# A change to a kernel

A Trainium2 kernel in raw Bass. Each change is traced through the code before it is run; then its result is given, and at the end why.

## The inputs

From the reference program:

~~~python
kernel_name = 'mk_gnn_resnorm_d4_gnn_r32_b39a66'
~~~

The reference program's inputs, by name, type and shape:

~~~text
x: float32 [3125, 256]
src: int32 [53125]
dst: int32 [53125]
edge_attr_8: float32 [53125, 8]
edge_weight: float32 [53125]
L0_gnn_W: float32 [4, 64, 256]
L0_gnn_attn: float32 [4, 128]
L1_gnn_W_in: float32 [256, 256]
L1_gnn_b_in: float32 [256]
L1_gnn_W1: float32 [3, 256, 256]
L1_gnn_b1: float32 [3, 256]
L1_gnn_g1: float32 [3, 256]
L1_gnn_be1: float32 [3, 256]
L1_gnn_W2: float32 [3, 256, 256]
L1_gnn_b2: float32 [3, 256]
L1_gnn_g_out: float32 [3, 256]
L1_gnn_b_out: float32 [3, 256]
L2_gnn_W: float32 [256, 256]
L2_gnn_b: float32 [256]
L3_gnn_W: float32 [256, 256]
L3_gnn_b: float32 [256]
~~~

## The kernel

This version passes the check below. Parts that the changes do not touch are left out, as marked.

~~~python
import concourse.bass as bass
from concourse import mybir
from contextlib import ExitStack, contextmanager
F32 = mybir.dt.float32
I32 = mybir.dt.int32
BF16 = mybir.dt.bfloat16
U32 = mybir.dt.uint32
ALU = mybir.AluOpType
ACT = mybir.ActivationFunctionType
AX = mybir.AxisListType
P = 128
N = 3125
E = 53125
D = 256
H, OUT = 4, 64
LAYERS = 3
KC = D // P
# ... lines 18 to 23 left out
RING = 4
BPC = 4
BPI = RING * BPC
GROUP = 2 * P
SHIFT = GROUP.bit_length() - 1
BPG = GROUP // P
GPC = BPC // BPG
GPI = RING * GPC
# ... lines 32 to 37 left out
HW = OUT + 1
HZ = H * HW
AW = HZ + 1
PARTS = 3
ZW = AW + PARTS * H // 2
LROWS = P * EC + GROUP
AWAY = -1.0e6
NEG = -2.0 ** 100
SLOPE = 0.01
# ... lines 47 to 53 left out
AHEAD = 3
# ... lines 55 to 61 left out
class Chain:
    def __init__(self, engine, sem):
        self.engine, self.sem, self.n = engine, sem, 0
# ... lines 65 to 67 left out
    def wait(self):
        self.engine.wait_ge(self.sem, self.n)
    def step(self, instruction):
        self(instruction)
        self.wait()
def build(nc, A):
# ... lines 74 to 87 left out
    with ExitStack() as outer:
        def sb(name, shape, dt=F32, where=outer):
            return where.enter_context(nc.sbuf_tensor(name, shape, dt))
# ... lines 91 to 93 left out
        iota = sb("iota", [P, P])
# ... lines 95 to 149 left out
        before = sb("before", [P, P], F32, pre)
# ... lines 151 to 189 left out
        def positions(last, ahead, sizes, pos):
# ... lines 191 to 200 left out
            last.wait()
            last.step(nc.vector.tensor_copy(pos[:, :], pos_f[:, :]))
        def count_tiles(last, counts):
# ... lines 204 to 206 left out
            last.wait()
        with ExitStack() as ps, stage(
            "s_cleared", "s_edges", "s_const", "s_pool", "s_chain", "s_dve", "s_pe", "s_x", "s_attr",
        ) as ((s_cleared, s_edges, s_const, s_pool, s_chain, s_dve, s_pe, s_x, s_attr), block):
# ... lines 211 to 213 left out
            def _(sp):
                def load(name, to, first):
                    sp.dma_start(to[0:EFULL, :], A[name][first:EFULL * EC + first].rearrange("(p c) -> p c", c=EC)).then_inc(s_edges, 16)
                    sp.dma_start(to[EFULL:EFULL + 1, 0:ETAIL - first],
                                 A[name][EFULL * EC + first:E].rearrange("(p c) -> p c", p=1)).then_inc(s_edges, 16)
# ... lines 219 to 232 left out
            def _(pool):
                nc.gpsimd.memset(ident[:, :], 0.0).then_inc(s_pool, 1)
                nc.gpsimd.memset(before[:, :], 1.0).then_inc(s_pool, 1)
# ... lines 236 to 293 left out
        with ExitStack() as ps, stage("s_chain", "s_staged", "s_scat0", "s_scat1", "s_seen", "s_dve", "s_pe", "s_copied") as (
                (s_chain, s_staged, s_scat0, s_scat1, s_seen, s_dve, s_pe, s_copied), block):
            s_scat = (s_scat0, s_scat1)
            sums2 = ps.enter_context(nc.psum_tensor("sums2", [P, 2, 32], F32))
            rec_stage = sb("rec_stage", [P, 2, SU, REC], F32, ps)
            pos_stage = sb("pos_stage", [P, 2, SU], U32, ps)
            pos_dst = sb("pos_dst", [P, EC], U32, ps)
# ... lines 301 to 310 left out
            def _(dve):
                with dve.If(is_unordered(dve)):
# ... lines 313 to 316 left out
                    def copy(col, h):
                        nc.vector.tensor_scalar(rec_stage[:, h, :, :], rec_dst[:, bass.ds(col, SU), :], 1.0, None, ALU.mult).then_inc(s_staged, 1)
                        nc.vector.tensor_scalar(pos_stage[:, h, :], pos_dst[:, bass.ds(col, SU)], 1.0, None, ALU.mult).then_inc(s_staged, 1)
# ... lines 320 to 326 left out
            def _(pe):
                with pe.If(is_unordered(pe)):
                    pe.wait_ge(s_dve, 1)
                    nc.tensor.matmul(sums2[:, 0, 0:NT + 1], before[:, :], count_dst[:, :], start=True, stop=True)
                    nc.tensor.matmul(sums2[:, 1, 0:NT + 1], every[:, :], count_dst[:, :], start=True, stop=True).then_inc(s_pe, 1)
            @block.gpsimd
            def _(pool):
                with pool.If(is_unordered(pool)):
                    with pool.Fori(0, SITER) as it:
                        for h in range(2):
                            pool.wait_ge(s_staged, it * 4 + 2 * h + 2)
                            pool.sem_inc(s_seen, 1)
                            for j in range(SU):
                                pool.indirect_dma_start(list_dst_d, bass.IndirectOffsetOnAxis(ap=pos_stage[:, h, j:j + 1], axis=0),
# ... lines 341 to 343 left out
        def load_by_dst(engine, first, count, s_rows):
            with engine.Fori(0, count // 4) as i:
                for j in range(4):
                    g = i * 4 + (first + j)
                    row = engine.value_load(row_by_dst[0:1, bass.ds(g, 1)], min_val=0, max_val=E)
                    engine.dma_start(list_dst[:, bass.ds(g * BPG, BPG), :],
                                     list_dst_d[bass.ds(row, GROUP), :].rearrange("(p b) w -> p b w", p=P)).then_inc(s_rows, 16)
        def layer_norm(dve, last, act_sem, sqrt_sem):
            for t in range(NT):
                last(nc.vector.bn_stats(stats[:, t, :], x[:, t, :]))
            last.wait()
            for t in range(NT):
                last(nc.vector.bn_aggr(meanvar[:, t, :], stats[:, t, :]))
            last.wait()
# ... lines 358 to 360 left out
            for t in range(NT):
                last(nc.vector.tensor_scalar(x[:, t, :], x[:, t, :], meanvar[:, t, 0:1], rstd[:, t:t + 1],
                                             ALU.subtract, ALU.mult))
            last.wait()
        def to_feature_major(source, s_out):
            with ExitStack() as ps, stage("s_turned", "s_copied") as ((s_turned, s_copied), block):
                turned = [ps.enter_context(nc.psum_tensor(f"turned{i}_{s_out}", [P, 4 * P], F32)) for i in range(4)]
                units = [(k, t, min(4, NT - t)) for t in range(0, NT, 4) for k in range(KC)]
                @block.tensor
                def _(pe):
                    for n, (k, t0, nt) in enumerate(units):
                        if n >= 4:
                            pe.wait_ge(s_copied, n - 3)
                        for t in range(nt):
                            last = nc.tensor.transpose(turned[n % 4][:, t * P:(t + 1) * P],
# ... lines 376 to 378 left out
                def _(act):
                    for n, (k, t0, nt) in enumerate(units):
                        act.wait_ge(s_turned, n + 1)
                        nc.scalar.activation(xT[:, k, t0 * P:(t0 + nt) * P], turned[n % 4][:, 0:nt * P],
                                             ACT.Copy).then_inc(s_copied, 1)
        def project(tag, loads, width, finish, table, table_width):
            with ExitStack() as ps, stage("s_w", "s_prod", "s_fin", "s_stored") as ((s_w, s_prod, s_fin, s_stored), block):
                prod = [ps.enter_context(nc.psum_tensor(f"prod{i}_{tag}", [P, 512], F32)) for i in range(4)]
# ... lines 387 to 413 left out
        def aggregate(tag, edges, tile_of_group, weighted):
            BANKS = 8
            with ExitStack() as ps, stage("s_index", "s_seen", "s_gath0", "s_gath1", "s_gath2", "s_gath3", "s_select",
                                          "s_sum", "s_added") as (
                    (s_index, s_seen, *s_gath, s_select, s_sum, s_added), block):
                total = [ps.enter_context(nc.psum_tensor(f"total{i}_{tag}", [P, 512], F32)) for i in range(BANKS)]
                @block.scalar
                def _(act):
                    with act.Fori(0, ITER) as it:
                        for r in range(RING):
                            act.wait_ge(s_sum, it * GPI + (r + 1) * GPC)
                            nc.scalar.activation(slot_node[:, r, 0:BPC], edges[:, bass.ds(it * BPI + r * BPC, BPC), 0],
                                                 ACT.Copy).then_inc(s_index, 1)
                @block.gpsimd
                def _(pool):
                    with pool.Fori(0, ITER) as it:
                        for r in range(RING):
                            pool.wait_ge(s_index, it * RING + (r + 1))
                            pool.sem_inc(s_seen, 1)
                            for j in range(BPC):
                                pool.indirect_dma_start(gathered[:, r, j, 0:D], None, node_d,
                                                        bass.IndirectOffsetOnAxis(ap=slot_node[:, r, j:j + 1], axis=0)
                                                        ).then_inc(s_gath[r], 16)
                @block.tensor
                def _(pe):
                    pe.sem_inc(s_sum, GPI)
                    with pe.Fori(0, ITER) as it:
                        for r in range(RING):
                            pe.wait_ge(s_gath[r], it * (16 * BPC) + 16 * BPC)
                            pe.wait_ge(s_select, it * BPI + (r + 1) * BPC)
                            for g in range(r * GPC, (r + 1) * GPC):
                                pe.wait_ge(s_added, it * GPI + (g + 1 + GPI - BANKS))
                                for b in range(BPG):
                                    j = (g - r * GPC) * BPG + b
                                    last = nc.tensor.matmul(total[g % BANKS][:, 0:D], select[:, r, j, :], gathered[:, r, j, 0:D],
                                                            start=b == 0, stop=b == BPG - 1)
                                last.then_inc(s_sum, 1)
                @block.vector
                def _(dve):
                    def one_hots(it, r):
                        dve.wait_ge(s_sum, it * GPI + (r + 1) * GPC)
                        for j in range(BPC):
                            at = edges[:, bass.ds(it * BPI + (r * BPC + j), 1), :]
                            if weighted:
                                one = nc.vector.tensor_scalar(select[:, r, j, :], iota[:, :], at[:, 0, 1:2], at[:, 0, 2:3],
                                                              ALU.is_equal, ALU.mult)
                            else:
                                one = nc.vector.tensor_scalar(select[:, r, j, :], iota[:, :], at[:, 0, 1:2], None, ALU.is_equal)
                            one.then_inc(s_select, 1)
                    def add(it, r):
                        for g in range(r * GPC, (r + 1) * GPC):
                            group = it * GPI + g
                            t = dve.value_load(tile_of_group[0:1, bass.ds(group, 1)], min_val=0, max_val=TRASH)
                            dve.wait_ge(s_sum, group + (GPI + 1))
                            dve.wait_ge(s_added, group + GPI)
                            nc.vector.tensor_tensor(acc[:, bass.ds(t, 1), 0:D], total[g % BANKS][:, 0:D],
                                                    acc[:, bass.ds(t, 1), 0:D], ALU.add).then_inc(s_added, 1)
                    dve.sem_inc(s_added, GPI)
                    with dve.Fori(0, ITER) as it:
                        for r in range(RING):
                            one_hots(it, r)
                            if r:
                                add(it, r - 1)
                        add(it, RING - 1)
        first_table(nc, A, stage, locals())
        pre.close()
        gathered = sb("gathered", [P, RING, BPC, ZW])
        select = sb("select", [P, RING, BPC, P])
# ... lines 482 to 486 left out
        def h0_rows(t, prod):
            if t is None:
                return acc
            return nc.vector.tensor_tensor(acc[:, t, 0:D], prod[:, 0:D], brow[:, :], ALU.add)
# ... lines 491 to 510 left out
        def rows4(t, prod):
            if t is None:
                return acc
            return nc.vector.tensor_scalar(acc[:, t, 0:D], prod[:, 0:D], dinv[:, t:t + 1], None, ALU.mult)
# ... lines 515 to 523 left out
def residual_norm(nc, stage, v, tag, acc, how):
    x, brow, dinv, rstd, meanvar, eps, big = (v[n] for n in ("x", "brow", "dinv", "rstd", "meanvar", "eps", "big"))
    A = v["A"]
    with stage("s_chain", "s_bias", "s_var", "s_std", "s_pre", "s_tanh") as ((s_chain, s_bias, s_var, s_std, s_pre, s_tanh), block):
# ... lines 528 to 547 left out
        def _(dve):
# ... lines 549 to 551 left out
            if how is None:
                last.step(nc.vector.tensor_tensor(x[:, :, :], x[:, :, :], acc[:, 0:NT, 0:D], ALU.add))
            if how == "unit":
                for t in range(NT):
                    last(nc.vector.tensor_tensor(acc[:, t, 0:D], acc[:, t, 0:D], brow[:, :], ALU.add))
                last.wait()
                for t in range(NT):
                    last(nc.vector.tensor_scalar(acc[:, t, 0:D], acc[:, t, 0:D], 0.0, None, ALU.max))
                last.wait()
                last.step(nc.vector.tensor_tensor(big[:, 0:NT, 0:D], acc[:, 0:NT, 0:D], acc[:, 0:NT, 0:D], ALU.mult))
# ... lines 562 to 566 left out
                for t in range(NT):
                    last(nc.vector.scalar_tensor_tensor(x[:, t, :], acc[:, t, 0:D], rstd[:, t:t + 1], x[:, t, :],
                                                        ALU.mult, ALU.add))
                last.wait()
                dve.sem_inc(s_tanh, 1)
            if how == "tanh":
                for t in range(NT):
                    last(nc.vector.scalar_tensor_tensor(acc[:, t, 0:D], acc[:, t, 0:D], dinv[:, t:t + 1], brow[:, :],
                                                        ALU.mult, ALU.add))
                    last.wait()
                    dve.sem_inc(s_pre, 1)
                for t in range(NT):
                    dve.wait_ge(s_tanh, t + 1)
                    last(nc.vector.scalar_tensor_tensor(x[:, t, :], acc[:, t, 0:D], v["zero_mean"][:, 0:1], x[:, t, :],
                                                        ALU.add, ALU.add))
                last.wait()
            v["layer_norm"](dve, last, s_var, s_std)
def layer_mlp(nc, A, stage, v):
# ... lines 585 to 587 left out
    with ExitStack() as own:
        bstats = sb(f"bstats{l}", [P, KC, len(CHUNKS), 6], F32, own)
        bmv = sb(f"bmv{l}", [P, KC, 2], F32, own)
        scale = sb(f"bscale{l}", [P, KC], F32, own)
# ... lines 592 to 594 left out
        for m, (src, dst) in enumerate(((xT, hT), (hT, xT))):
            with ExitStack() as ps, stage("s_w", "s_prod", "s_out", "s_stat", "s_std", "s_chain", "s_coef", "s_vec") as (
                    (s_w, s_prod, s_out, s_stat, s_std, s_chain, s_coef, s_vec), block):
                prod = [ps.enter_context(nc.psum_tensor(f"mlp{l}{m}{i}", [P, NCOL], F32)) for i in range(4)]
# ... lines 599 to 618 left out
                def _(act):
                    act.wait_ge(s_vec, 16 * 3 * KC)
                    for u, (c, n, f) in enumerate(units):
                        act.wait_ge(s_prod, u + 1)
                        nc.scalar.activation(dst[:, f, c:c + n], prod[u % 4][:, 0:n], ACT.Identity,
                                             bias=column[:, 3 * m, f:f + 1]).then_inc(s_out, 1)
                    act.wait_ge(s_stat, 1)
                    nc.scalar.activation(scale[:, :], bmv[:, :, 1], ACT.Sqrt, bias=v["eps"][:, 0:1]).then_inc(s_std, 1)
                    act.wait_ge(s_coef, 1)
                    for f in range(KC):
                        nc.scalar.activation(dst[:, f, :], dst[:, f, :], ACT.Relu, bias=shift[:, f:f + 1], scale=scale[:, f:f + 1])
                @block.vector
                def _(dve):
# ... lines 632 to 637 left out
                    last.wait()
                    for f in range(KC):
                        last(nc.vector.bn_aggr(bmv[:, f, :], bstats[:, f, :, :]))
                    last.wait()
                    dve.sem_inc(s_stat, 1)
                    dve.wait_ge(s_std, 1)
                    last.step(nc.vector.reciprocal(scale[:, :], scale[:, :]))
                    last.step(nc.vector.tensor_tensor(scale[:, :], scale[:, :], column[:, 3 * m + 1, :], ALU.mult))
                    last.step(nc.vector.tensor_tensor(shift[:, :], bmv[:, :, 0], scale[:, :], ALU.mult))
                    last.step(nc.vector.tensor_tensor(shift[:, :], column[:, 3 * m + 2, :], shift[:, :], ALU.subtract))
                    dve.sem_inc(s_coef, 1)
        with ExitStack() as ps, stage("s_turned", "s_copied", "s_stored") as ((s_turned, s_copied, s_stored), block):
            turned = [ps.enter_context(nc.psum_tensor(f"back{l}{i}", [P, 2, D], F32)) for i in range(4)]
            units = [(t, min(2, NT - t)) for t in range(0, NT, 2)]
            @block.tensor
            def _(pe):
                for n, (t0, nt) in enumerate(units):
                    if n >= 4:
                        pe.wait_ge(s_copied, n - 3)
                    for t in range(nt):
                        for k in range(KC):
                            last = nc.tensor.transpose(turned[n % 4][:, t, k * P:(k + 1) * P],
# ... lines 660 to 662 left out
            def _(act):
                for n, (t0, nt) in enumerate(units):
                    act.wait_ge(s_turned, n + 1)
                    nc.scalar.activation(acc[:, t0:t0 + nt, 0:D], turned[n % 4][:, 0:nt, :], ACT.Copy).then_inc(s_copied, 1)
# ... lines 667 to 673 left out
def first_table(nc, A, stage, v):
    sb, rows, z_d, xT, big, acc, w_sb, w2_sb, dst_score, pos_src = (
        v[n] for n in ("sb", "rows", "z_d", "xT", "big", "acc", "w_sb", "w2_sb", "dst_score", "pos_src"))
    with ExitStack() as ps, ExitStack() as small, stage(
            "s_zero", "s_load", "s_prod", "s_weights", "s_row", "s_ready", "s_stored", "s_rows", "s_chain", "s_dve",
            "s_pe", "s_parts") as (
            (s_zero, s_load, s_prod, s_weights, s_row, s_ready, s_stored, s_rows, s_chain, s_dve, s_pe, s_parts), block):
        a_diag = sb("a_diag", [P, KC, 2 * H], F32, small)
        rest = sb("rest", [P, NT, H], F32, small)
        score_w = ps.enter_context(nc.psum_tensor("score_w", [P, KC, 2 * H], F32))
        prod = [ps.enter_context(nc.psum_tensor(f"z_prod{i}", [P, 512], F32)) for i in range(3)]
        sums = ps.enter_context(nc.psum_tensor("sums3", [P, 2, 32], F32))
        totals = ps.enter_context(nc.psum_tensor("totals", [P, 8], F32))
        wide = [ps.enter_context(nc.psum_tensor(f"wide_b{i}", [P, 512], F32)) for i in range(2)]
        heads = w_sb[:, :, 0:HZ].rearrange("p k (h o) -> p k h o", h=H)
        parts = big[:, :, AW:ZW].bitcast(BF16)
        scores = big[:, :, 0:HZ].rearrange("p t (h o) -> p t h o", h=H)[:, :, :, OUT]
        @block.sync
        def _(sp):
# ... lines 693 to 695 left out
            for h in range(H):
                at = (h * OUT) % P
                for side in range(2):
                    c = side * H + h
                    sp.dma_start(a_diag[at:at + OUT, h * OUT // P, c:c + 1],
                                 A["L0_gnn_attn"][0, side * OUT:(side + 1) * OUT].rearrange("(p a) -> p a", a=1)).then_inc(s_load, 16)
            for k in range(KC):
                sp.dma_start(xT[:, k, 0:N], A["xT"][k * P:(k + 1) * P, :]).then_inc(s_load, 16)
                sp.dma_start(heads[:, k, :, 0:OUT],
# ... lines 705 to 711 left out
        def _(pool):
            nc.gpsimd.memset(a_diag[:, :, :], 0.0).then_inc(s_zero, 1)
            nc.gpsimd.memset(xT[:, :, N:NPAD], 0.0).then_inc(s_zero, 1)
            nc.gpsimd.memset(big[:, :, HZ:AW], 1.0).then_inc(s_zero, 1)
# ... lines 716 to 718 left out
        def _(pe):
# ... lines 720 to 726 left out
            for t in range(NT):
                if t >= 3:
                    pe.wait_ge(s_row, t - 2)
                for k in range(KC):
                    last = nc.tensor.matmul(prod[t % 3][:, 0:HZ + H], xT[:, k, t * P:(t + 1) * P], w_sb[:, k, :],
# ... lines 732 to 734 left out
            nc.tensor.matmul(sums[:, 0, 0:NT + 1], v["before"][:, :], v["count_src"][:, :], start=True, stop=True)
# ... lines 736 to 739 left out
        def _(act):
            act.wait_ge(s_prod, 1)
            nc.scalar.activation(heads[:, :, :, OUT], score_w[:, :, 0:H], ACT.Copy)
            nc.scalar.activation(w_sb[:, :, HZ:HZ + H], score_w[:, :, H:2 * H], ACT.Copy).then_inc(s_weights, 1)
            for t in range(NT):
                act.wait_ge(s_prod, t + 2)
                nc.scalar.activation(dst_score[:, t, :], prod[t % 3][:, HZ:HZ + H], ACT.Copy)
                nc.scalar.activation(big[:, t, 0:HZ], prod[t % 3][:, 0:HZ], ACT.Copy).then_inc(s_row, 1)
            v["load_by_dst"](act, 0, GROUPS // 2, s_rows)
        @block.vector
        def _(dve):
            last = Chain(dve, s_chain)
            v["tile_numbers"](last, v["key_src"], v["tile_f"])
            last(nc.vector.scalar_tensor_tensor(v["rec_src"][:, :, 1], v["tile_f"][:, :], -float(P), v["rec_src"][:, :, 1],
                                                ALU.mult, ALU.add))
            v["count_tiles"](last, v["count_src"])
            dve.wait_ge(s_row, NT)
            first = scores
            for i in range(PARTS):
                to = parts[:, :, i * H:(i + 1) * H]
                last.step(nc.vector.tensor_copy(to, first))
                if i < PARTS - 1:
                    last.step(nc.vector.tensor_tensor(rest[:, :, :], first, to, ALU.subtract))
                    first = rest[:, :, :]
# ... lines 764 to 767 left out
            last.step(nc.vector.tensor_scalar(sizes_i[:, :], sums[:, 1, 0:NT + 1], float(GROUP - 1), None, ALU.add))
            last.step(nc.vector.tensor_scalar(sizes_i[:, :], sizes_i[:, :], SHIFT, None, ALU.logical_shift_right))
            last.step(nc.vector.tensor_scalar(sizes[:, :], sizes_i[:, :], float(GROUP), None, ALU.mult))
# ... lines 771 to 774 left out
            last.step(nc.vector.scalar_tensor_tensor(pos_src[:, :], slot_p[:, :], float(BLOCKS + SPARE), slot_b[:, :],
                                                     ALU.mult, ALU.add))
            v["tables"](last, step, v["tile_by_src"], totals[0:NT, 0:1], totals[0:NT, 1:2], wide)
            dve.wait_ge(s_rows, 16 * GROUPS)
            at = v["list_dst"][:, :, 1].rearrange("p (g b) -> p g b", b=BPG)
            last.step(nc.vector.tensor_tensor(at, at, v["key_by_dst"][:, :].rearrange("p (g b) -> p g b", b=1).broadcast_to(
                [P, GROUPS, BPG]), ALU.subtract))
def attention(nc, A, stage, v):
    sb, z_d, x, acc, ident, iota, gathered, select, slot_node, dst_score = (
        v[n] for n in ("sb", "z_d", "x", "acc", "ident", "iota", "gathered",
                       "select", "slot_node", "dst_score"))
    edges, dinv, rec_src, pos_src = v["list_dst"], v["dinv"], v["rec_src"], v["pos_src"]
    tile_of_group = v["tile_by_dst"]
    with ExitStack() as own:
        node_state = sb("node_state", [P, NT + 1, 2 * H], F32, own)
        raise_to = sb("raise_to", [P, 2 * H], F32, own)
        pick = sb("pick", [P, H, P], BF16, own)
        ident4 = sb("ident4", [P, H, P], BF16, own)
        ident_b = sb("ident_b", [P, P], BF16, own)
        pick_col = sb("pick_col", [P, H], F32, own)
        miss = sb("miss", [P, 4, GROUP], BF16, own)
        select_t = sb("select_t", [P, 2, GROUP], F32, own)
        one = sb("one", [P, 1], F32, own)
        neg = sb("neg", [P, 1], F32, own)
        score_t = sb("score_t", [P, 2, GROUP], BF16, own)
        block_top = sb("block_top", [P, H], F32, own)
        node_side = sb("node_side", [P, 2 * H], F32, own)
        raised = sb("raised", [P, H], F32, own)
        keep = sb("keep", [P, 4, H], F32, own)
        logit = sb("logit", [P, 2, BPG, H], F32, own)
        logit2 = sb("logit2", [P, BPG, H], F32, own)
        rec_stage = sb("rec_stage_src", [P, 2, SB, REC], F32, own)
        pos_stage = sb("pos_stage_src", [P, 2, SB], U32, own)
        with stage("s_init") as ((s_init,), block):
            @block.vector
            def _(dve):
                last = Chain(dve, s_init)
                nc.vector.tensor_copy(node_state[:, :, 0:H], dst_score[:, :, :])
                nc.vector.memset(node_state[:, :, H:2 * H], NEG * SLOPE)
                nc.vector.memset(raise_to[:, :], NEG)
                nc.vector.memset(score_t[:, :, :], 0.0)
                nc.vector.memset(one[:, :], 1.0)
                nc.vector.memset(neg[:, :], NEG)
                nc.vector.tensor_copy(ident_b[:, :], ident[:, :])
                nc.vector.tensor_copy(ident4[:, :, :], ident[:, :].rearrange("p (a m) -> p a m", a=1).broadcast_to([P, H, P]))
                last.step(nc.vector.tensor_tensor(pick_col[:, :], ident[:, 0:H], ident[:, H:2 * H], ALU.add))
                last.step(nc.vector.tensor_tensor(pick_col[:, :], pick_col[:, :], ident[:, 2 * H:3 * H], ALU.add))
                last.step(nc.vector.tensor_copy(pick[:, :, :], pick_col[:, :].rearrange("p (h m) -> p h m", m=1).broadcast_to([P, H, P])))
        names = ("s_index", "s_seen", "s_gath0", "s_gath1", "s_gath2", "s_gath3", "s_hot", "s_miss", "s_turned", "s_score_t",
                 "s_miss_t", "s_masked_t", "s_chain", "s_top", "s_nodes", "s_keep", "s_select_t", "s_side", "s_logit", "s_exp", "s_row",
                 "s_sum", "s_scaled", "s_added", "s_stage0", "s_stage1", "s_scat0", "s_scat1")
        with ExitStack() as ps, stage(*names) as (
                (s_index, s_seen, s_gath0, s_gath1, s_gath2, s_gath3, s_hot, s_miss, s_turned, s_score_t,
                 s_miss_t, s_masked_t, s_chain, s_top, s_nodes, s_keep, s_select_t, s_side, s_logit, s_exp, s_row,
# ... lines 829 to 837 stand in the diff
                    engine.wait_ge(sem, value)
            def place_of(g):
                g = g % GPI
                return g // GPC, (g % GPC) * BPG
            def turns(engine, body):
                body(0, first=True, last=False)
                with engine.Fori(1, ITER - 1) as it:
                    body(it, first=False, last=False)
                body(ITER - 1, first=False, last=True)
            @block.sync
            def _(sp):
                def load(i, h):
                    col = i * (2 * SB) + h * SB
                    sp.dma_start(rec_stage[:, h, :, :], rec_src[:, bass.ds(col, SB), :]).then_inc(s_stage[h], 16)
                    sp.dma_start(pos_stage[:, h, :], pos_src[:, bass.ds(col, SB)]).then_inc(s_stage[h], 16)
                for h in range(2):
                    load(0, h)
                with sp.Fori(1, SPAIRS) as i:
                    for h in range(2):
                        sp.wait_ge(s_scat[h], i * (16 * SB))
                        load(i, h)
            @block.gpsimd
            def _(pool):
                def turn(it, h, pair):
                    for r in range(RING):
                        pool.wait_ge(s_index, it * RING + (r + 1))
                        pool.sem_inc(s_seen, 1)
                        for j in range(BPC):
                            pool.indirect_dma_start(gathered[:, r, j, 0:ZW], None, z_d,
                                                    bass.IndirectOffsetOnAxis(ap=slot_node[:, r, j:j + 1], axis=0)
                                                    ).then_inc(s_gath[r], 16)
                        if pair is not None:
                            if r == 0:
                                pool.wait_ge(s_stage[h], pair * 32 + 32)
                                pool.sem_inc(s_seen, 1)
                            for j in range(r * SG, (r + 1) * SG):
                                pool.indirect_dma_start(
                                    v["list_src_d"], bass.IndirectOffsetOnAxis(ap=pos_stage[:, h, j:j + 1], axis=0),
                                    rec_stage[:, h, j, :], None).then_inc(s_scat[h], 16)
                turn(0, 0, None)
                with pool.Fori(0, SPAIRS) as pair:
                    for h in range(2):
                        turn(pair * 2 + (h + 1), h, pair)
                for it in range(2 * SPAIRS + 1, ITER):
                    turn(it, 0, None)
                for h in range(2):
                    pool.wait_ge(s_scat[h], 16 * SB * SPAIRS)
            @block.scalar
            def _(act):
                def index(it, r):
                    nc.scalar.activation(slot_node[:, r, :], edges[:, bass.ds(it * BPI + r * BPC, BPC), 0],
                                         ACT.Copy).then_inc(s_index, 1)
                def copy_scores(it, g):
# ... lines 891 to 897 stand in the diff
                    act.wait_ge(s_hot, n + 1)
                    wait(act, s_masked_t, n - 3)
                    nc.scalar.activation(miss[:, g % 4, :].rearrange("p (b m) -> p b m", m=P), select[:, r, b0:b0 + BPG, :], ACT.Identity,
                                         scale=-NEG, bias=neg[:, 0:1]).then_inc(s_miss, 1)
                def copy_miss(it, g):
# ... lines 903 to 929 stand in the diff
                            if not (last and ahead):
                                wait(act, s_sum, n - 1)
# ... lines 932 to 942 stand in the diff
            def _(pe):
                def turn_miss(it, g):
# ... lines 945 to 961 stand in the diff
                    r, b0 = place_of(g)
                    pe.wait_ge(s_row, n + 1)
                    pe.wait_ge(s_hot, n + 1)
                    wait(pe, s_added, n - 1)
                    for b in range(BPG):
                        ins = nc.tensor.matmul(total[g % 2][:, 0:AW], select[:, r, b0 + b, :],
                                               gathered[:, r, b0 + b, 0:AW], start=b == 0, stop=b == BPG - 1)
                    ins.then_inc(s_sum, 1)
                def spread(it, g):
                    n = it * GPI + g
                    pe.wait_ge(s_score_t, n + 1)
                    wait(pe, s_top, n)
                    for b in range(BPG):
                        nc.tensor.matmul(masked_t[:, b, :, :], miss[:, g % 4, b * P:(b + 1) * P], ident4[:, :, :],
                                         start=True, stop=False)
                        for q in range(H):
                            ins = nc.tensor.matmul(masked_t[:, b, q, :], pick[:, q, :], score_t[:, g % 2, b * P:(b + 1) * P],
                                                   start=False, stop=q == H - 1)
                    ins.then_inc(s_masked_t, 1)
# ... lines 981 to 1073 stand in the diff
                (s_chain, s_deg, s_root, s_var, s_std, s_rows), block):
            @block.sync
            def _(sp):
                sp.dma_start(v["list_src"][:, :, :], v["list_src_d"].rearrange("(p b) w -> p b w", p=P)[:, 0:BLOCKS, :]).then_inc(s_rows, 16)
                sp.wait_ge(s_rows, 16)
            @block.scalar
            def _(act):
                act.wait_ge(s_deg, 1)
                nc.scalar.activation(dinv[:, :], dinv[:, :], ACT.Sqrt).then_inc(s_root, 1)
                act.wait_ge(s_var, 1)
                nc.scalar.activation(v["rstd"][:, :], v["meanvar"][:, :, 1], ACT.Sqrt, bias=v["eps"][:, 0:1]).then_inc(s_std, 1)
            @block.vector
            def _(dve):
                last = Chain(dve, s_chain)
                last.step(nc.vector.tensor_scalar(dinv[:, :], acc[:, 0:NT, HZ], 1.0, None, ALU.add))
                dve.sem_inc(s_deg, 1)
                sums = acc[:, 0:NT, 0:HZ].rearrange("p t (q o) -> p t q o", q=H)
                last.step(nc.vector.tensor_scalar(rden[:, :, :], sums[:, :, :, OUT], DEN_EPS, None, ALU.max))
                last.step(nc.vector.reciprocal(rden[:, :, :], rden[:, :, :]))
                for q in range(H):
                    last(nc.vector.tensor_tensor(sums[:, :, q, 0:OUT], sums[:, :, q, 0:OUT],
                                                 rden[:, :, q:q + 1].broadcast_to([P, NT, OUT]), ALU.mult))
                last.wait()
                for q in range(H):
                    last(nc.vector.tensor_tensor(x[:, :, q * OUT:(q + 1) * OUT], x[:, :, q * OUT:(q + 1) * OUT],
                                                 sums[:, :, q, 0:OUT], ALU.add))
                last.wait()
# ... lines 1101 to 1106 left out
def kernel(**inputs):
# ... lines 1108 to 1112 left out
    laid["W_rows"] = _np.ascontiguousarray(_np.asarray(inputs["L0_gnn_W"]).reshape(H * OUT, D))
# ... lines 1114 to 1123 left out
~~~

## The check

Each version is built for the chip and then run in the instruction-level simulator with its race detector on. The run must end, and the outputs must be finite and agree with the reference within bounds. A version can fail by a data race, a semaphore race, a deadlock, NaN or inf, wrong values, a read of memory that it has not written, or a refusal by the build. The simulator fills memory that was never written with NaN and refuses most reads of bytes that still belong to an earlier tile. The race detector takes semaphore waits and drains, with what follows from them, as order. Queue order serves between TensorE's matmuls and transposes, except in the row-tile case below; on another engine it does not order a compute instruction's write after an earlier compute instruction's read, whatever the distance. It also counts as data races, when nothing orders them, two engines on one PSUM bank and 32-partition quadrant, reads included; two matmuls from different row tiles of one tiling mode into one bank and quadrant; and two Pool instructions in which different Q7 cores both read or both write the same 16 partitions, the cores being counted from each operand's start partition. A wait on an engine's compute instruction covers its earlier compute instructions. Most reads of SBUF or PSUM bytes last written under another tensor's name are refused, padding included.

## Change 1, to the kernel above

~~~diff
--- before.py
+++ after.py
@@ -829,9 +829,9 @@
                  s_sum, s_scaled, s_added, s_stage0, s_stage1, s_scat0, s_scat1), block):
             s_gath, s_stage, s_scat = (s_gath0, s_gath1, s_gath2, s_gath3), (s_stage0, s_stage1), (s_scat0, s_scat1)
             masked_t = ps.enter_context(nc.psum_tensor("masked_t", [P, BPG, H, P], F32))
-            miss_t = ps.enter_context(nc.psum_tensor("miss_t", [P, 2 * 512], BF16))
-            turned = ps.enter_context(nc.psum_tensor("turned", [P, 2 * 512], BF16))
-            side = ps.enter_context(nc.psum_tensor("side", [P, BPG, 2 * H], F32))
+            miss_t = ps.enter_context(nc.psum_tensor("miss_t", [P, 2, GROUP], BF16))
+            turned = ps.enter_context(nc.psum_tensor("turned", [P, 2, GROUP], BF16))
+            side = ps.enter_context(nc.psum_tensor("side", [P, 2, BPG, 2 * H], F32))
             total = [ps.enter_context(nc.psum_tensor(f"total{i}", [P, 512], F32)) for i in range(2)]
             def wait(engine, sem, value):
                 if not isinstance(value, int) or value > 0:
@@ -891,7 +891,7 @@
                     n = it * GPI + g
                     act.wait_ge(s_turned, n + 1)
                     wait(act, s_masked_t, n - 1)
-                    nc.scalar.activation(score_t[0:PARTS * H, g % 2, :], turned[0:PARTS * H, 0:GROUP], ACT.Copy).then_inc(s_score_t, 1)
+                    nc.scalar.activation(score_t[0:PARTS * H, g % 2, :], turned[0:PARTS * H, g % 2, :], ACT.Copy).then_inc(s_score_t, 1)
                 def make_miss(it, g):
                     n = it * GPI + g
                     r, b0 = place_of(g)
@@ -903,27 +903,31 @@
                     n = it * GPI + g
                     act.wait_ge(s_miss_t, n + 1)
                     wait(act, s_side, n - 1)
-                    nc.scalar.activation(select_t[:, g % 2, :], miss_t[:, 0:GROUP], ACT.Identity, scale=-1.0 / NEG,
+                    nc.scalar.activation(select_t[:, g % 2, :], miss_t[:, g % 2, :], ACT.Identity, scale=-1.0 / NEG,
                                          bias=one[:, 0:1]).then_inc(s_select_t, 1)
+                def weigh(n, g):
+                    r, b0 = place_of(g)
+                    act.wait_ge(s_logit, n + 1)
+                    slot_rows = gathered[:, r, b0:b0 + BPG, 0:HZ].rearrange("p b (q o) -> p b q o", q=H)
+                    nc.scalar.activation(slot_rows[:, :, :, OUT], logit[:, g % 2, :, :], ACT.Exp).then_inc(s_exp, 1)
+                    act.wait_ge(s_exp, n + 1)
+                    for b in range(BPG):
+                        for q in range(H):
+                            ins = nc.scalar.activation(slot_rows[:, b, q, 0:OUT], slot_rows[:, b, q, 0:OUT], ACT.Identity,
+                                                       scale=slot_rows[:, b, q, OUT:HW])
+                    ins.then_inc(s_row, 1)
                 def body(it, first, last):
                     for g in range(GPI):
                         n = it * GPI + g
-                        r, b0 = place_of(g)
+                        if not (last and g >= GPI - 2):
+                            copy_scores(it, g + 2)
                         if not (last and g == GPI - 1):
-                            copy_scores(it, g + 1)
                             copy_miss(it, g + 1)
                         act.wait_ge(s_nodes, n + 1)
                         wait(act, s_added, n - 3)
                         nc.scalar.activation(keep[:, g % 4, :], raised[:, :], ACT.Exp).then_inc(s_keep, 1)
-                        act.wait_ge(s_logit, n + 1)
-                        slot_rows = gathered[:, r, b0:b0 + BPG, 0:HZ].rearrange("p b (q o) -> p b q o", q=H)
-                        nc.scalar.activation(slot_rows[:, :, :, OUT], logit[:, g % 2, :, :], ACT.Exp).then_inc(s_exp, 1)
-                        act.wait_ge(s_exp, n + 1)
-                        for b in range(BPG):
-                            for q in range(H):
-                                ins = nc.scalar.activation(slot_rows[:, b, q, 0:OUT], slot_rows[:, b, q, 0:OUT], ACT.Identity,
-                                                           scale=slot_rows[:, b, q, OUT:HW])
-                        ins.then_inc(s_row, 1)
+                        if not (first and g == 0):
+                            weigh(n - 1, (g - 1) % GPI)
                         if g % GPC == 1:
                             c = (g // GPC - 1) % RING
                             ahead = 1 if g > 1 else 0
@@ -932,11 +936,14 @@
                                 index(it + ahead, c)
                         if not (last and g >= GPI - AHEAD):
                             make_miss(it, g + AHEAD)
+                    if last:
+                        weigh(n, GPI - 1)
                 for r in range(RING - 1):
                     index(0, r)
                 for g in range(AHEAD):
                     make_miss(0, g)
                 copy_scores(0, 0)
+                copy_scores(0, 1)
                 copy_miss(0, 0)
                 turns(act, body)
             @block.tensor
@@ -945,17 +952,17 @@
                     n = it * GPI + g
                     r, b0 = place_of(g)
                     pe.wait_ge(s_miss, n + 1)
-                    wait(pe, s_select_t, n)
+                    wait(pe, s_select_t, n - 1)
                     for b in range(BPG):
-                        ins = nc.tensor.transpose(miss_t[:, b * P:(b + 1) * P], miss[:, g % 4, b * P:(b + 1) * P], ident_b[:, :])
+                        ins = nc.tensor.transpose(miss_t[:, g % 2, b * P:(b + 1) * P], miss[:, g % 4, b * P:(b + 1) * P], ident_b[:, :])
                     ins.then_inc(s_miss_t, 1)
                 def turn_scores(it, g):
                     n = it * GPI + g
                     r, b0 = place_of(g)
                     pe.wait_ge(s_gath[r], (it + g // GPI) * (16 * BPC) + 16 * BPC)
-                    wait(pe, s_score_t, n)
+                    wait(pe, s_score_t, n - 1)
                     for b in range(BPG):
-                        ins = nc.tensor.transpose(turned[0:PARTS * H, b * P:(b + 1) * P],
+                        ins = nc.tensor.transpose(turned[0:PARTS * H, g % 2, b * P:(b + 1) * P],
                                                   gathered[:, r, b0 + b, AW:ZW].bitcast(BF16), ident_b[:, :])
                     ins.then_inc(s_turned, 1)
                 def sum_rows(n, g):
@@ -981,93 +988,106 @@
                 def body(it, first, last):
                     for g in range(GPI):
                         n = it * GPI + g
-                        r, b0 = place_of(g)
-                        end = last and g == GPI - 1
-                        if not end:
-                            turn_scores(it, g + 1)
-                            turn_miss(it, g + 1)
+                        if not (last and g == GPI - 1):
                             spread(it, g + 1)
+                        if not (first and g < 2):
+                            sum_rows(n - 2, (g - 2) % GPI)
+                        if not (last and g >= GPI - 2):
+                            turn_scores(it, g + 2)
+                            turn_miss(it, g + 2)
                         pe.wait_ge(s_select_t, n + 1)
                         pe.wait_ge(s_nodes, n + 1)
-                        wait(pe, s_logit, n)
+                        wait(pe, s_logit, n - 1)
                         for b in range(BPG):
-                            ins = nc.tensor.matmul(side[:, b, :], select_t[:, g % 2, b * P:(b + 1) * P], node_side[:, :],
+                            ins = nc.tensor.matmul(side[:, g % 2, b, :], select_t[:, g % 2, b * P:(b + 1) * P], node_side[:, :],
                                                    start=True, stop=True)
                         ins.then_inc(s_side, 1)
-                        if not (first and g == 0):
-                            sum_rows(n - 1, (g - 1) % GPI)
                     if last:
-                        sum_rows(n, GPI - 1)
-                turn_scores(0, 0)
-                turn_miss(0, 0)
+                        for back in (1, 0):
+                            sum_rows(n - back, GPI - 1 - back)
+                for g in range(2):
+                    turn_scores(0, g)
+                    turn_miss(0, g)
                 spread(0, 0)
                 turns(pe, body)
             @block.vector
             def _(dve):
-                LINKS = 7
-                def one_hots(it, g):
+                NODE_LINKS, SLOT_LINKS = 4, 3
+                def one_hot(it, g, b):
                     n = it * GPI + g
                     r, b0 = place_of(g)
                     wait(dve, s_sum, n - (GPI - 1))
-                    for b in range(BPG):
-                        at = edges[:, bass.ds(n * BPG + b, 1), 1]
-                        ins = nc.vector.tensor_scalar(select[:, r, b0 + b, :], iota[:, :], at, None, ALU.is_equal)
-                    ins.then_inc(s_hot, 1)
-                def add(n, g, t):
+                    ins = nc.vector.tensor_scalar(select[:, r, b0 + b, :], iota[:, :], edges[:, bass.ds(n * BPG + b, 1), 1],
+                                                  None, ALU.is_equal)
+                    if b == BPG - 1:
+                        ins.then_inc(s_hot, 1)
+                def rescale(n, g, t):
                     dve.wait_ge(s_keep, n + 1)
                     wait(dve, s_added, n)
                     sums = acc[:, bass.ds(t, 1), 0:HZ].rearrange("p a (q o) -> p (a q) o", q=H)
                     nc.vector.tensor_tensor(sums, sums,
                                             keep[:, g % 4, :].rearrange("p (q a) -> p q a", a=1).broadcast_to([P, H, HW]),
                                             ALU.mult).then_inc(s_scaled, 1)
+                def add(n, g, t):
                     dve.wait_ge(s_scaled, n + 1)
                     dve.wait_ge(s_sum, n + 1)
                     nc.vector.tensor_tensor(acc[:, bass.ds(t, 1), :], total[g % 2][:, 0:AW], acc[:, bass.ds(t, 1), :],
                                             ALU.add).then_inc(s_added, 1)
                 def tile_of(n):
                     return dve.value_load(tile_of_group[0:1, bass.ds(n, 1)], min_val=0, max_val=TRASH)
+                def logits(n, g, link):
+                    r, b0 = place_of(g)
+                    dve.wait_ge(s_side, n + 1)
+                    scores = gathered[:, r, b0:b0 + BPG, 0:HZ].rearrange("p b (q o) -> p b q o", q=H)
+                    link(nc.vector.tensor_tensor(logit2[:, :, :], scores[:, :, :, OUT], side[:, g % 2, :, 0:H], ALU.add))
+                    link(nc.vector.scalar_tensor_tensor(logit2[:, :, :], logit2[:, :, :], SLOPE, logit2[:, :, :],
+                                                        ALU.mult, ALU.max))
+                    link(nc.vector.tensor_tensor(logit2[:, :, :], logit2[:, :, :], side[:, g % 2, :, H:2 * H], ALU.subtract))
+                    nc.vector.tensor_scalar(logit[:, g % 2, :, :], logit2[:, :, :], 0.0, None, ALU.min).then_inc(s_logit, 1)
                 def body(it, first, last):
-                    before = [] if first else [tile_of(it * GPI - 2), tile_of(it * GPI - 1)]
+                    before = [] if first else [tile_of(it * GPI - back) for back in (3, 2, 1)]
                     for g in range(GPI):
                         n = it * GPI + g
-                        r, b0 = place_of(g)
-                        c = [n * LINKS]
-                        def link(ins):
+                        c = [0 if first and g == 0 else n * (NODE_LINKS + SLOT_LINKS) - SLOT_LINKS]
+                        def link(ins, between=None):
                             ins.then_inc(s_chain, 1)
                             c[0] = c[0] + 1
+                            if between:
+                                between()
                             dve.wait_ge(s_chain, c[0])
+                        old = not (first and g < 3)
+                        ahead = not (last and g >= GPI - AHEAD)
                         t = tile_of(n)
                         dve.wait_ge(s_masked_t, n + 1)
                         nc.vector.tensor_reduce(block_top[:, :], masked_t[:, :, :, :].rearrange("p b q e -> p q b e"),
                                                 AX.XY, ALU.max).then_inc(s_top, 1)
+                        if ahead:
+                            one_hot(it, g + AHEAD, 0)
                         dve.wait_ge(s_top, n + 1)
                         state = node_state[:, bass.ds(t, 1), :]
-                        link(nc.vector.tensor_tensor(block_top[:, :], block_top[:, :], state[:, 0, 0:H], ALU.add))
+                        link(nc.vector.tensor_tensor(block_top[:, :], block_top[:, :], state[:, 0, 0:H], ALU.add),
+                             (lambda: one_hot(it, g + AHEAD, 1)) if ahead else None)
                         link(nc.vector.scalar_tensor_tensor(raise_to[:, H:2 * H], block_top[:, :], SLOPE, block_top[:, :],
-                                                            ALU.mult, ALU.max))
+                                                            ALU.mult, ALU.max),
+                             (lambda: rescale(n - 3, (g - 3) % GPI, before[0])) if old else None)
                         wait(dve, s_side, n)
-                        ins = nc.vector.tensor_tensor(node_side[:, :], state[:, 0, :], raise_to[:, :], ALU.max)
-                        link(ins)
+                        link(nc.vector.tensor_tensor(node_side[:, :], state[:, 0, :], raise_to[:, :], ALU.max))
                         wait(dve, s_keep, n)
                         link(nc.vector.tensor_tensor(raised[:, :], state[:, 0, H:2 * H], node_side[:, H:2 * H], ALU.subtract))
                         nc.vector.tensor_scalar(state[:, 0, H:2 * H], node_side[:, H:2 * H], 1.0, None, ALU.mult).then_inc(s_nodes, 1)
-                        if not (first and g < 2):
-                            add(n - 2, (g - 2) % GPI, before.pop(0))
+                        if old:
+                            add(n - 3, (g - 3) % GPI, before.pop(0))
                         before.append(t)
-                        if not (last and g >= GPI - AHEAD):
-                            one_hots(it, g + AHEAD)
-                        dve.wait_ge(s_side, n + 1)
-                        scores = gathered[:, r, b0:b0 + BPG, 0:HZ].rearrange("p b (q o) -> p b q o", q=H)
-                        link(nc.vector.tensor_tensor(logit2[:, :, :], scores[:, :, :, OUT], side[:, :, 0:H], ALU.add))
-                        link(nc.vector.scalar_tensor_tensor(logit2[:, :, :], logit2[:, :, :], SLOPE, logit2[:, :, :],
-                                                            ALU.mult, ALU.max))
-                        link(nc.vector.tensor_tensor(logit2[:, :, :], logit2[:, :, :], side[:, :, H:2 * H], ALU.subtract))
-                        nc.vector.tensor_scalar(logit[:, g % 2, :, :], logit2[:, :, :], 0.0, None, ALU.min).then_inc(s_logit, 1)
+                        if not (first and g == 0):
+                            logits(n - 1, (g - 1) % GPI, link)
                     if last:
-                        for back in (1, 0):
+                        logits(n, GPI - 1, link)
+                        for back in (2, 1, 0):
+                            rescale(n - back, GPI - 1 - back, before[0])
                             add(n - back, GPI - 1 - back, before.pop(0))
                 for g in range(AHEAD):
-                    one_hots(0, g)
+                    for b in range(BPG):
+                        one_hot(0, g, b)
                 turns(dve, body)
         rden = sb("rden", [P, NT, H], F32, own)
         with stage("s_chain", "s_deg", "s_root", "s_var", "s_std", "s_rows") as (
~~~

### Trace

1. The hunks, in order.
- PSUM shapes: `miss_t` and `turned` become `[P, 2, GROUP]` BF16, `side` becomes `[P, 2, BPG, 2 * H]` F32.
- `copy_scores` reads `turned[.., g % 2, :]`.
- `copy_miss` reads `miss_t[:, g % 2, :]`; `weigh` runs one group late; `copy_scores` runs two ahead.
- ScalarE tail `weigh(n, GPI - 1)` and prologue `copy_scores(0, 1)`.
- `turn_miss` and `turn_scores` write half `g % 2`; their waits on `s_select_t` and `s_score_t` drop from `n` to `n - 1`.
- TensorE body: `spread` first, `sum_rows` two late, turns two ahead, `side[:, g % 2]` behind `s_logit >= n - 1`; the prologue turns groups 0 and 1.
- VectorE: `add` split into `rescale` and `add`, three late; `logits` one late; `one_hot` per block; new `s_chain` base.

2. Constants and bytes. GROUP = 256, BPG = 2, GPC = 2, GPI = 8, H = 4, AHEAD = 3. `turned` and `miss_t` were 1024 × 2 = 2048 bytes per partition, a bank's worth each. Each is now 2 × 256 × 2 = 1024 bytes, halves at offsets 0 and 512. `side` is 2 × 2 × 8 × 4 = 128 bytes, halves at 0 and 64. The total shrinks. A bank is 2048 bytes and `masked_t` ahead of them is 4096. Padded to a bank or packed, bank-aligned placement puts both halves of each tensor in one bank. The allocator's lines are not printed; no placement separates all three pairs of halves, since `side` would have to straddle a boundary at exactly 64 bytes.

3. The rule. The Trainium skill, "PSUM — Partial Sum Buffer", states that two engines on one bank and quadrant collide even at disjoint columns, and that the guard goes by bank and quadrant, not by address. The check counts such an unordered pair as a data race. The `g % 2` halves therefore separate addresses but not banks.

4. Is `turned` ordered in the prologue? TensorE issues `turn_scores(0, 0)`, `turn_miss(0, 0)`, `turn_scores(0, 1)`, `turn_miss(0, 1)`.
- `turn_scores(0, 0)`, n = 0: writes `turned[0:12, 0, :]`, raises `s_turned` to 1.
- `turn_scores(0, 1)`, n = 1: waits `s_gath[0] >= 64` and `wait(pe, s_score_t, 0)`. The helper tests `value > 0`, so this wait is not emitted. It writes `turned[0:12, 1, :]`.
- ScalarE `copy_scores(0, 0)`: waits `s_turned >= 1`, skips `s_masked_t` at −1, reads `turned[0:12, 0, :]`.

The read and the second write are both in quadrant 0 of one bank. Between the two turns TensorE waits only `s_miss >= 1`, raised by `make_miss(0, 0)`, which ScalarE issues before `copy_scores(0, 0)`; that covers nothing of the read. In the other direction ScalarE waited for `s_turned >= 1` only, which does not cover the second write. The old `wait(pe, s_score_t, n)` with n = 1 held the write until the read had finished. Neither access is now ordered after the other: a bank conflict.

5. Is `miss_t` ordered? `turn_miss(0, 1)` waits `s_miss >= 2`, skips `s_select_t` at 0, and writes `miss_t[:, 1, :]`. `copy_miss(0, 0)` reads `miss_t[:, 0, :]` after `s_miss_t >= 1`. It follows `copy_scores(0, 1)`, which waited `s_turned >= 2`; that covers TensorE through `turn_scores(0, 1)`, and `turn_miss(0, 1)` comes after it. A second unordered pair, on all four quadrants.

6. Middle trips for `turned` and `miss_t`. At n = 4, `spread(5)` waits `s_score_t >= 6`, covering `copy_scores` of group 5, before `turn_scores(6)`; the steady state of `turned` is thereby closed. `turn_miss(6)` waits `s_select_t >= 5`, covering `copy_miss(4)` only. `copy_miss(5)` follows `copy_scores(6)`, which waited `s_turned >= 7`, not covering `turn_miss(6)`. The `miss_t` conflict repeats on every trip.

7. Is `side` ordered? At n = 1 the matmul into `side[:, 1]` skips `s_logit` at 0 and waits `s_nodes >= 2`. VectorE raises that in its body n = 1 and only afterwards runs `logits(0)`, reading `side[:, 0]` after `s_side >= 1`. The write may overlap the read in one bank. In general `s_logit >= n - 1` covers `logits(n - 2)`, leaving `logits(n - 1)` open: a third conflict.

8. `s_chain` counts. Body 0 makes 4 links from base 0. Body 1 starts at 7 − 3 = 4 and makes 7, ending at 11; body 2 starts at 14 − 3 = 11. The last tail `logits` continues from `c[0]`. The counts agree.

9. Could a deadlock come before step 4? VectorE's prologue `one_hot` for groups 0 to 2 skips `s_sum` (n − 7 is negative) and raises `s_hot` to 3. ScalarE runs `index` three times, then `make_miss` 0 to 2. Pool gathers ring slot 0 after `s_index >= 1`, which serves groups 0 and 1. Both turns and both copies are reachable.

10. Later progress. `index` at n = 1 waits `s_sum >= 0`, skipped. At n = 3 it waits `s_sum >= 2`, needing `sum_rows(1)` in TensorE body 3, after `spread(4)`, which needs `s_score_t >= 5` from ScalarE body 2 and `s_top >= 4`. `sum_rows(1)` needs `s_row >= 2`, from `weigh(1)` in ScalarE body 2. VectorE body 3 `add(0)` needs `s_sum >= 1`, from TensorE body 2. `sum_rows(2)` in body 4 needs `s_added >= 1` from that add. ScalarE's `keep` at n = 4 needs `s_added >= 1`, and `s_nodes >= 5` already implies VectorE passed `add(0)`. `one_hot` of group 8, in body 5, needs `s_sum >= 1`. These trips show no cycle.

11. Remaining reuse. `total[g % 2]`: `sum_rows(m)` waits `s_added >= m - 1`, covering `add(m - 2)` on the same tensor. `keep[:, g % 4]`: the write at n waits `s_added >= n - 3`, and `add(n - 4)` follows `rescale(n - 4)` through `s_scaled`. `rescale(m)` waits `s_added >= m` for the previous `acc` update. `score_t[g % 2]` for group m waits `s_masked_t >= m - 1`, covering `spread(m - 2)`. The operands keep their engines, memories and dtypes; `logits` takes one PSUM input per instruction; transpose outputs start at offsets 0, 256, 512 and 768 bytes, all 4-byte aligned.

12. Weighing. The build has no printed ground for refusal: the declared PSUM bytes fall and operands stay legal. The semaphore counts traced agree and the prologue is reachable. The earliest fault is the pair in step 4, `turn_scores(0, 1)` against `copy_scores(0, 0)` on the bank of `turned`, unordered on every schedule; steps 5 to 7 add the same fault on `miss_t` and `side`. The forecast is a data race by PSUM bank conflict.

Verdict before the run: it fails with a data race (chance of passing: 3 in 100).

### Result

The version failed with a data race.

~~~text
PsumBankConflict: PSUM bank conflict (core 0): Activation READ(turned) and the earlier PE WRITE(turned) both use PSUM bank 3, partitions 0-31, and nothing orders them: the earlier instruction is PE instruction #72 and engine Activation is only synchronized with PE instructions through #68.
Prior Instruction I-2561 :  PE Matmult out=[dt.bfloat16@turned_set+384:[[512, 12], [1, 128]]] in=[dt.bfloat16@ident_b_set:[[128, 128], [1, 128]], dt.bfloat16@gathered_set+2124:[[8544, 128], [1, 12]]] start_tensor_calc=True stop_tensor_calc=True is_transpose=True tile_size=(128, 32) tile_position=(0, 0)  update:S[s_turned_5]++1
Current Instruction I-1928 : ACT Activation wait:S[s_turned_5]>=1 out=[dt.bfloat16@score_t_set:[[512, 12], [1, 256]]] in=[dt.bfloat16@turned_set:[[512, 12], [1, 256]], 0, 1, 0] func=ActivationFunctionType.Copy  update:S[s_score_t_5]++1
~~~

## Trying a fix

Step 4 found this fault: PE instruction #72 is the transpose writing `turned_set+384` for group 1, while Activation's `copy_scores(0, 0)` waits `s_turned_5>=1`, covering PE through #68, in bank 3. With both halves of each tensor in one bank, as laid out here, `turn_scores`, `turn_miss` and `side` need all earlier reads counted; eight banks cannot hold separate banks for all three pairs.

~~~diff
--- before.py
+++ after.py
@@ -953,5 +953,5 @@
                     r, b0 = place_of(g)
                     pe.wait_ge(s_miss, n + 1)
-                    wait(pe, s_select_t, n - 1)
+                    wait(pe, s_select_t, n)
                     for b in range(BPG):
                         ins = nc.tensor.transpose(miss_t[:, g % 2, b * P:(b + 1) * P], miss[:, g % 4, b * P:(b + 1) * P], ident_b[:, :])
@@ -961,5 +961,5 @@
                     r, b0 = place_of(g)
                     pe.wait_ge(s_gath[r], (it + g // GPI) * (16 * BPC) + 16 * BPC)
-                    wait(pe, s_score_t, n - 1)
+                    wait(pe, s_score_t, n)
                     for b in range(BPG):
                         ins = nc.tensor.transpose(turned[0:PARTS * H, g % 2, b * P:(b + 1) * P],
@@ -998,5 +998,5 @@
                         pe.wait_ge(s_select_t, n + 1)
                         pe.wait_ge(s_nodes, n + 1)
-                        wait(pe, s_logit, n - 1)
+                        wait(pe, s_logit, n)
                         for b in range(BPG):
                             ins = nc.tensor.matmul(side[:, g % 2, b, :], select_t[:, g % 2, b * P:(b + 1) * P], node_side[:, :],
~~~

Each write into `turned`, `miss_t` or `side` now follows the previous group's read, in prologue and loop. The new risk is deadlock, but `copy_miss(n + 1)` needs only `turn_scores(n + 2)`, issued before `turn_miss(n + 2)`, and `logits(n - 1)` needs only `side` of n - 1. The `s_logit` wait also orders the tail's reuse of `logit2` through `s_side`. Counts and space stay put, so passing is likely, short of another hidden reuse. Chance of passing: 88 in 100.

The patched version passed the check.

The run confirms that the three restored waits clear the conflict and bring no deadlock; it was not run on a chip, and no run tested a wait alone. It is a cure. It gives up writing one half while the other is read; the look-ahead stays. "needs only `turn_scores(n + 2)`" is false: `copy_miss(n + 1)` also waits `s_miss_t >= n + 2` and `s_side >= n`. "needs only `side`" is false too: `logits(n - 1)` follows VectorE's `s_nodes`, `s_keep` and `s_sum` work.

## Why change 1 failed

The deciding rule comes from the Trainium skill, "PSUM — Partial Sum Buffer", and the message agrees: two engines on one bank and quadrant collide even at disjoint columns. On a chip, overlap raises `PSUM_COLLISION` (status 1004) and the reader mostly gets wrong data.

Before the change, `wait(pe, s_score_t, n)`, `wait(pe, s_select_t, n)` and `wait(pe, s_logit, n)` held each write until the previous read had finished.

The trace in hindsight. Step 4 decided it. Step 2 rested on an allocator that is not printed; the message places `turned` in bank 3. Its "no placement separates all three pairs of halves" is too strong, since the reason it gives names the placement that would part the halves of `side`; what holds is that bank-aligned placement parts none of them. The conflicts of steps 5 to 7 recount correctly but were not run on their own.

The trace missed one later fault, not run: in the tail, `logits(n, GPI - 1, link)` overwrites `logit2` right after `logits(n - 1, ...)` read it. In the failing version its `s_side >= n + 1` wait reaches only `s_logit >= n - 1`, which covers `logits(n - 2)`. In the patched version TensorE waits `s_logit >= n` before that `side` write, so the read comes first.

To carry over. When a PSUM tensor is double-buffered by an index and the writer's wait drops from `n` to `n - 1`, work out which bank each half lies in. Where the halves share one 2 KiB bank and quadrant, a write to one must still be ordered against another engine's read of the other, for example by the full wait or by another wait that covers the read, as the `s_score_t` wait of `spread` does for `turned` in the loop. Run the prologue by hand, where the relaxed wait reaches 0 and is skipped.
